# A change to a kernel

A Trainium2 kernel in Tile. Each change is traced through the code before it is run; then its result is given, and at the end why.

## The inputs

From the reference program:

~~~python
kernel_name = 'mk_gnn_resnorm_d4_gnn_r16_8f65f5'
~~~

The reference program's inputs, by name, type and shape:

~~~text
x: float32 [6250, 256]
src: int32 [106250]
dst: int32 [106250]
edge_type_16: int32 [106250]
edge_type_32: int32 [106250]
edge_weight1: float32 [106250, 1]
L0_gnn_W_l: float32 [256, 256]
L0_gnn_b_l: float32 [256]
L0_gnn_W_r: float32 [256, 256]
L0_gnn_gamma: float32 [256]
L0_gnn_beta: float32 [256]
L1_gnn_relvectors: float32 [16, 256]
L1_gnn_w_ih: float32 [768, 256]
L1_gnn_w_hh: float32 [768, 256]
L1_gnn_b_ih: float32 [768]
L1_gnn_b_hh: float32 [768]
L2_gnn_bases: float32 [8, 256, 256]
L2_gnn_w_comp: float32 [32, 8]
L3_gnn_W_qkv: float32 [256, 768]
L3_gnn_W_o: float32 [256, 256]
L3_gnn_ln1_g: float32 [256]
L3_gnn_ln1_b: float32 [256]
L3_gnn_W_i: float32 [256, 1024]
L3_gnn_W_out2: float32 [1024, 256]
L3_gnn_ln2_g: float32 [256]
L3_gnn_ln2_b: float32 [256]
~~~

## The kernel

This version passes the check below. Parts that the changes do not touch are left out, as marked.

~~~python
from contextlib import ExitStack
import numpy as np
import concourse.bass as bass
import concourse.tile as tile
from concourse import mybir
from concourse._compat import with_exitstack
F32 = mybir.dt.float32
F32R = mybir.dt.float32r
BF16 = mybir.dt.bfloat16
I32 = mybir.dt.int32
AF = mybir.ActivationFunctionType
ALU = mybir.AluOpType
# ... lines 13 to 18 stand in the diff
NP = N + 128
K = 15
LB = 48
STEP = 128 * K - LB
G = -(-E // STEP)
NSORT = 1 << 17
LASTK = -(-(E - STEP * (G - 1) + LB) // 128)
BIG = 1.0e30
CHECKED = "clamped or a node number"
def _kg(g):
    return K if g < G - 1 else LASTK
def _bc(ap, p=128):
    return bass.AP(tensor=ap.tensor, offset=ap.offset, ap=[[0, p]] + [list(s) for s in ap.ap[1:]])
class _Gnn:
    def __init__(self, ctx, tc, a):
        self.ctx, self.tc, self.nc, self.a = ctx, tc, tc.nc, a
    def setup(self):
        nc, a = self.nc, self.a
        cp = self.cp = self.ctx.enter_context(self.tc.tile_pool(name="const", bufs=1))
        dp = self.ctx.enter_context(self.tc.tile_pool(name="dram", bufs=1, space=DRAM))
        self.t1 = dp.tile([N + G * 128, 2 * D], F32, name="t1")
        self.t2 = dp.tile([NP, D], F32, name="t2")
        self.kv = dp.tile([NP, 2 * D], F32, name="kv")
        self.xq = dp.tile([NP, 4 * D], F32, name="xq")
# ... lines 43 to 45 left out
        xs = self.xstack = ExitStack()
        ep = self.ep = xs.enter_context(self.tc.tile_pool(name="early", bufs=1))
        src = self.src = ep.tile([128, G, K], I32, name="src")
        nc.sync.dma_start(src[:, 0:2], a["srcA"][:, 0:2])
        nc.sync.dma_start(src[:, 2:], a["srcA"][:, 2:])
        ngi = self.ngi = cp.tile([128, G + 1], I32, name="ngi")
        nc.scalar.dma_start(ngi, _bc(a["ng"]))
        rel = self.rel = ep.tile([128, G, K], F32, name="rel")
        iof = self.iof = cp.tile([128, 128], F32, name="iof")
        nc.gpsimd.iota(iof, pattern=[[1, 128]], base=0, channel_multiplier=0, allow_small_or_imprecise_dtypes=True)
# ... lines 56 to 58 left out
        nc.vector.tensor_tensor(self.ident, iof, iop, ALU.is_equal)
# ... lines 60 to 62 left out
        raw = cp.tile([128, G + 1], F32, name="raw")
        nc.vector.tensor_copy(raw, ngi)
        nc.vector.tensor_tensor_scan(ngf, raw, raw, 0.0, ALU.max, ALU.max)
        nc.vector.tensor_copy(ngi, ngf)
        cnt = self.cnt = cp.tile([128, G], F32, name="cnt")
        nc.vector.tensor_tensor(cnt, ngf[:, 1:], ngf[:, 0:G], ALU.subtract)
        self.msk = cp.tile([128, G], F32, name="msk")
        nc.vector.tensor_tensor(self.msk, iop[:, 0:G], cnt, ALU.is_lt)
        with self.tc.tile_pool(name="setup", bufs=1) as sp:
            dst = sp.tile([128, G, K], I32, name="dst")
            nc.scalar.dma_start(dst, a["dstA"])
            nc.vector.tensor_copy(rel, dst)
            nc.vector.tensor_tensor(rel, rel, ngf[:, 0:G, None].to_broadcast([128, G, K]), ALU.subtract)
        rows = self.rows = cp.tile([128, G], I32, name="rows")
        with self.tc.tile_pool(name="setup2", bufs=1) as sp:
            rf = sp.tile([128, G], F32, name="rf")
            df = sp.tile([128, G], F32, name="df")
            nc.gpsimd.iota(df, pattern=[[128, G]], base=N, channel_multiplier=1, allow_small_or_imprecise_dtypes=True)
            nc.vector.tensor_tensor(rf, ngf[:, 0:G], iop[:, 0:G], ALU.add)
            nc.vector.tensor_tensor(rf, rf, df, ALU.subtract)
# ... lines 83 to 97 stand in the diff
        r0 = g * n
        n = min(n, NP - r0)
        for t in (self.t1, self.t2, self.kv, self.xq):
            for c in range(0, t.shape[1], 2 * D):
                w = min(2 * D, t.shape[1] - c)
                nc.sync.dma_start(t[r0:r0 + n, c:c + w], self.z[0:n, 0:w])
        if g == 0:
            nc.sync.dma_start(self.a["out"][N:NP], self.z[:, 0:D])
    def node0(self, g):
        return self.nc.values_load(self.ngi[0:1, g:g + 1], engines=SP, min_val=0, max_val=N,
                                   skip_runtime_bounds_check_because=CHECKED)
    def gather(self, out, table, idx):
        return self.nc.gpsimd.indirect_dma_start(out=out, out_offset=None, in_=table,
                                                 in_offset=bass.IndirectOffsetOnAxis(ap=idx, axis=0))
# ... lines 112 to 131 left out
    def layer0(self, background):
# ... lines 133 to 135 left out
        with ExitStack() as ctx:
            pool = lambda n, b, **k: ctx.enter_context(tc.tile_pool(name=n, bufs=b, **k))
# ... lines 138 to 143 left out
            nc.scalar.dma_start(blb, _bc(a["bl"]))
# ... lines 145 to 150 left out
            outT = self.xg.rearrange("p g (h n) -> p g h n", h=2)
            sums = wp.tile([128, 2, G], F32, name="sums")
            c = 0
            for g in range(G):
                nr = self.node0(g)
                xt = wk.tile([128, 2, 128], F32, name="xt")
                nc.sync.dma_start(xt, a["xT"].rearrange("(h p) n -> p h n", p=128)[:, :, bass.ds(nr, 128)])
                pa = ps.tile([128, D + 1], F32, name="pa")
                for j in range(_kg(g)):
# ... lines 160 to 163 left out
                    nc.vector.tensor_scalar(S, self.iof, self.rel[:, g, j:j + 1], None, ALU.is_equal)
                    nc.tensor.matmul(pa, S, t, start=j == 0, stop=j == _kg(g) - 1)
# ... lines 166 to 174 left out
                nc.scalar.copy(mT, pt)
                po = ps.tile([128, D], F32, name="po")
                for h in range(2):
                    nc.tensor.matmul(po, xt[:, h], W[:, 2 + h], start=h == 0, stop=False)
                for h in range(2):
                    nc.tensor.matmul(po, mT[:, h], W[:, h], start=False, stop=h == 1)
                ob = wk.tile([128, D], F32, name="ob")
                nc.vector.tensor_tensor(ob, po, blb, ALU.add)
# ... lines 183 to 189 left out
                on = wk.tile([128, D], F32, name="on")
# ... lines 191 to 226 left out
            for q in range(G // B3):
                rT = wk.tile([128, 2, B3, 128], F32, name="rT", bufs=3)
# ... lines 229 to 231 left out
                ys = wk.tile([128, B3, D], F32, name="ys", bufs=3)
                mvs = sm.tile([128, B3, 2], F32, name="mvs")
                for i in range(B3):
                    g = q * B3 + i
                    nr = self.node0(g)
                    xr = wk.tile([128, D], F32, name="xr", bufs=8)
                    nc.sync.dma_start(xr, a["x"][bass.ds(nr, 128), :])
# ... lines 239 to 247 left out
                for i in range(B3):
                    g = q * B3 + i
                    xg = self.xg[:, g]
                    nc.vector.tensor_scalar(xg, ys[:, i], mvs[:, i, 0:1], mvs[:, i, 1:2], ALU.subtract, ALU.mult)
                    hl = wk.tile([128, 2, D], F32R, name="hl", bufs=6)
                    nc.scalar.copy(hl[:, 0], xg)
                    nc.vector.tensor_tensor(hl[:, 1], xg, hl[:, 0].bitcast(F32), ALU.subtract)
                    st = nc.gpsimd.indirect_dma_start(
                        out=self.t1, out_offset=bass.IndirectOffsetOnAxis(ap=self.rows[:, g:g + 1], axis=0),
# ... lines 257 to 260 left out
    def layer1(self):
        nc, tc, a = self.nc, self.tc, self.a
        with ExitStack() as ctx:
            pool = lambda n, b, **k: ctx.enter_context(tc.tile_pool(name=n, bufs=b, **k))
# ... lines 265 to 273 left out
            typ = wp.tile([128, G, K], I32, name="typ")
# ... lines 275 to 283 left out
            nc.scalar.copy(RW[0:16, 0:512], prw[0:16])
            nc.scalar.copy(RW[0:16, 512:768], prn[0:16, 0])
# ... lines 286 to 296 left out
            for g in range(G):
                nr = self.node0(g)
                kg = _kg(g)
                oh = wk.tile([128, K, 16], BF16, name="oh")
                nc.vector.tensor_tensor(oh, self.iof[:, None, 0:16].to_broadcast([128, K, 16]),
                                        typ[:, g, :, None].to_broadcast([128, K, 16]), ALU.is_equal)
                pa = ps.tile([128, D], F32, name="pa", bufs=2)
                pc = ps.tile([16, 128], F32, name="pc")
                for j in range(kg):
# ... lines 306 to 312 left out
                    nc.vector.tensor_scalar(S, self.iof, self.rel[:, g, j:j + 1], None, ALU.is_equal)
                    Sb = sp.tile([128, 128], BF16, name="Sb")
                    nc.vector.tensor_scalar(Sb, self.iof, self.rel[:, g, j:j + 1], None, ALU.is_equal)
                    for h in range(2):
                        nc.tensor.matmul(pa, S, t[:, h].bitcast(F32R), start=j == 0 and h == 0,
                                         stop=j == kg - 1 and h == 1)
                    nc.tensor.matmul(pc, oh[:, j], Sb, start=j == 0, stop=j == kg - 1)
                red = wk.tile([128, D], F32, name="red")
                nc.scalar.copy(red, pa)
                ct = cts[g % 2]
                nc.scalar.copy(ct[0:16], pc)
                h_ = self.xg[:, g]
# ... lines 325 to 330 left out
                nc.scalar.copy(T, pt)
# ... lines 332 to 351 left out
                nc.vector.tensor_tensor(y, h_, n_, ALU.subtract)
# ... lines 353 to 356 left out
                nc.vector.tensor_scalar(h_, y, mv[:, 0:1], mv[:, 1:2], ALU.subtract, ALU.mult)
                nc.sync.dma_start(self.t2[bass.ds(nr, 128), :], h_)
                self.pickers(g, ps, wk)
    def windows(self):
        nc = self.nc
        w = self.win = self.ep.tile([128, G, K], F32, name="win")
        self.wini = self.ep.tile([1, G, K], I32, name="wini")
        with self.tc.tile_pool(name="winp", bufs=1) as sp:
            wi = sp.tile([128, G, K], I32, name="wi")
            nc.scalar.dma_start(wi, _bc(self.a["first"]))
            nc.vector.tensor_copy(w, wi)
            nc.vector.tensor_tensor(w, w, self.ngf[:, 0:G, None].to_broadcast([128, G, K]), ALU.subtract)
            nc.vector.tensor_scalar(w, w, 0.0, 128.0, ALU.max, ALU.min)
            nc.vector.tensor_copy(self.wini, w[0:1])
            nc.vector.tensor_tensor(w, self.rel, w, ALU.subtract)
    def layer2(self):
        nc, tc, a = self.nc, self.tc, self.a
        self.windows()
        with ExitStack() as ctx:
            pool = lambda n, b, **k: ctx.enter_context(tc.tile_pool(name=n, bufs=b, **k))
# ... lines 377 to 384 stand in the diff
            nc.scalar.dma_start(wgt, a["wgtA"])
            wc = wp.tile([32, 8], F32, name="wc")
            nc.scalar.dma_start(wc, a["wcomp"])
            wc3 = wp.tile([32, 3, 8], BF16, name="wc3")
            for i in range(3):
                nc.vector.tensor_copy(wc3[:, i], wc)
                nc.vector.tensor_tensor(wc, wc, wc3[:, i], ALU.subtract)
            b2 = wp.tile([128, D], F32, name="b2")
# ... lines 393 to 463 stand in the diff
        with tc.tile_pool(name="sort", bufs=1) as sp, tc.tile_pool(name="sortp", bufs=2, space=PSUM) as pp:
            buf = [sp.tile([128, W], F32, name=f"sort{i}") for i in range(2)]
            ints = [b.bitcast(I32) for b in buf]
            nc.scalar.dma_start(ints[0], a["srcS"])
            nc.scalar.dma_start(ints[1], a["dstS"])
            nc.vector.tensor_scalar(ints[0], ints[0], 13, 0x40000000, ALU.logical_shift_left, ALU.bitwise_or)
            nc.vector.tensor_tensor(ints[0], ints[0], ints[1], ALU.bitwise_or)
            pi = sp.tile([128, 1], I32, name="pi")
            nc.gpsimd.iota(pi, pattern=[[0, 1]], base=0, channel_multiplier=1)
            bit = sp.tile([128, 7], I32, name="bit")
# ... lines 474 to 483 left out
            yield
# ... lines 485 to 491 left out
            def transpose():
                for q in range(W // 512):
# ... lines 494 to 496 left out
                    nc.scalar.copy(buf[1 - cur][:, q * 512:(q + 1) * 512], pt.rearrange("p a b -> p (a b)"))
            for k in range(1, 18):
# ... lines 499 to 510 left out
                yield
                m = k - 1
                if k > 10:
                    transpose()
                    cur = 1 - cur
                    yield
                    while m >= 7:
# ... lines 518 to 520 left out
                        yield
                    transpose()
                    cur = 1 - cur
                    yield
                while m >= 0:
# ... lines 526 to 528 left out
                    yield
            edge = sp.tile([1, LB], I32, name="edge")
# ... lines 531 to 533 left out
            yield from self.by_source(buf, pp)
            self.sorted = True
            while self.sorted:
                yield
    def by_source(self, buf, pp):
        nc, tc = self.nc, self.tc
        cp = self.cp
        idx = self.idx3 = cp.tile([128, G, K], I32, name="idx3")
        rel = self.rel3 = self.ep.tile([128, G, K], F32, name="rel3")
        n3i = self.n3i = cp.tile([1, G + 1], I32, name="n3i")
        step = self.step = cp.tile([128, G, K], F32, name="step")
        self.ends = cp.tile([128, G, 2, K], BF16, name="ends")
        keys = self.keys.bitcast(I32)
        at = lambda off, ap: bass.AP(tensor=keys.tensor, offset=keys.offset + off, ap=ap)
        with tc.tile_pool(name="bysrc", bufs=1) as sp:
            ef, f = (b[:, 0:G * K].rearrange("p (g j) -> p g j", g=G) for b in buf)
            ek, t = ef.bitcast(I32), f.bitcast(I32)
            nc.sync.dma_start(ek, at(0, [[K, 128], [STEP, G], [1, K]]))
            nk = sp.tile([128, G], I32, name="nk")
            nc.sync.dma_start(nk, at(LB, [[0, 128], [STEP, G]]))
            yield
# ... lines 555 to 558 left out
            yield
# ... lines 560 to 567 left out
            yield
            nc.vector.tensor_tensor(rel, ef, n3[:, 0:G, None].to_broadcast([128, G, K]), ALU.subtract)
            yield
# ... lines 571 to 573 left out
            yield
            for i, j in ((0, 0), (1, K - 1)):
                nc.vector.tensor_tensor(f, rel, rel[:, :, j:j + 1].to_broadcast([128, G, K]), ALU.not_equal)
                nc.vector.tensor_scalar(self.ends[:, :, i], f, -BIG, None, ALU.mult)
                yield
            ft = sp.tile([G, 2, 128], F32, name="ft")
            for i, j in ((0, 0), (1, K - 1)):
# ... lines 581 to 584 left out
                nc.scalar.copy(ft[:, i], pt)
# ... lines 586 to 598 left out
        yield
        self.check_sources()
    def pickers(self, g, ps, wk):
        nc = self.nc
        for q in range(4):
# ... lines 604 to 606 left out
            for i in range(n4):
                c = 4 * q + i
                nc.vector.tensor_scalar(st[:, 0, i], self.iof, self.rel3[:, g, c:c + 1], None, ALU.is_equal)
                nc.tensor.transpose(pS[:, i], st[:, 0, i], self.identb)
            nc.scalar.copy(st[:, 1, 0:n4], pS[:, 0:n4])
            nc.sync.dma_start(self.pick[g * 4 + q][:, :, 0:n4], st[:, :, 0:n4])
    def layer3(self):
# ... lines 614 to 617 left out
        with ExitStack() as ctx:
            pool = lambda n, b, **k: ctx.enter_context(tc.tile_pool(name=n, bufs=b, **k))
# ... lines 620 to 631 left out
            nc.scalar.dma_start(g2, _bc(a["ln2"][0:1]))
# ... lines 633 to 638 left out
            flat = lambda v: v.rearrange("p h j -> p (h j)")
            heads = lambda v: v.rearrange("p (h d) -> p h d", h=8)
            def row(g):
                return nc.values_load(self.n3i[0:1, g:g + 1], engines=SP, min_val=0, max_val=N,
                                      skip_runtime_bounds_check_because=CHECKED)
            def scores(g, o):
                Q = wk.tile([128, 2, D], F32, name="Q", bufs=3)
                nc.sync.dma_start(Q.rearrange("p h d -> p (h d)"), self.xq[bass.ds(row(g), 128), 2 * D:])
# ... lines 647 to 650 left out
                for q in range(NQ):
# ... lines 652 to 654 left out
                    for j in range(n4):
                        self.gather(t[:, j].rearrange("p h d -> p (h d)"), self.kv[0:N],
                                    self.idx3[:, g, 4 * q + j:4 * q + j + 1])
                    st = wk.tile([128, 4, 128], BF16, name="st", bufs=3)
                    nc.sync.dma_start(st[:, 0:n4], self.pick[g * 4 + q][:, 1, 0:n4])
                    ST = wk.tile([128, 4, 128], F32R, name="ST", bufs=3)
                    nc.scalar.copy(ST[:, 0:n4], st[:, 0:n4])
                    pr = wk.tile([128, 4, D], F32, name="pr")
                    for j2 in range(0, n4, 2):
                        n2 = min(2, n4 - j2)
                        pq = ps.tile([128, 2, D], F32, name="pq", bufs=3)
# ... lines 666 to 670 left out
                        yield
# ... lines 672 to 678 left out
                yield
            def attend(g, o, att):
# ... lines 681 to 716 left out
                late = []
                for q, t in enumerate(o["t"]):
# ... lines 719 to 732 left out
                    def add(q=q, vw=vw, n4=n4, S=S):
                        for j in range(n4):
                            c = 4 * q + j
                            nc.tensor.matmul(pa, S[:, j], vw[:, j], start=c == 0, stop=c == K - 1)
                    late = [add]
# ... lines 738 to 753 left out
            def nodes(q, att):
                y = nk.tile([128, B3, D], F32, name="y")
                mv = sm.tile([128, B3, 2], F32, name="mv")
                xs = nk.tile([128, B3, 2, D], F32, name="xs")
# ... lines 758 to 760 left out
                for i in range(B3):
# ... lines 762 to 767 left out
                    po = ps.tile([128, D], F32, name="po")
# ... lines 769 to 775 left out
                pre = nk.tile([128, 2, B3, 128], F32, name="pre")
# ... lines 777 to 786 left out
                for c in range(8):
                    pi = ps.tile([128, B3, 128], F32, name="pi")
                    for h in range(2):
                        nc.tensor.matmul(pi.rearrange("p i n -> p (i n)"), Wi[:, h, c * 128:(c + 1) * 128],
                                         pre[:, h].rearrange("p i n -> p (i n)"), start=h == 0, stop=h == 1)
                    nc.scalar.activation(u[:, c], pi, AF.Gelu)
                    yield
                y2 = nk.tile([128, B3, D], F32, name="y2")
                mv2 = sm.tile([128, B3, 2], F32, name="mv2")
                for i in range(B3):
                    po = ps.tile([128, D], F32, name="po")
                    for c in range(8):
                        nc.tensor.matmul(po, u[:, c, i], Wu[:, c], start=c == 0, stop=False)
                        if c % 4 == 3:
                            yield
                    for h in range(2):
                        nc.tensor.matmul(po[:, h * 128:(h + 1) * 128], pre[:, h, i], self.ident, start=False, stop=h == 1)
                    nc.scalar.copy(y2[:, i], po)
                    stats(y2[:, i], mv2[:, i])
                    yield
                root(mv2, 1e-12)
                mv3 = sm.tile([128, B3, 2], F32, name="mv3")
                for i in range(B3):
                    v = y2[:, i]
                    nc.vector.scalar_tensor_tensor(v, v, mv2[:, i, 0:1], g2, ALU.subtract, ALU.mult)
                    nc.vector.scalar_tensor_tensor(v, v, mv2[:, i, 1:2], xs[:, i, 1], ALU.mult, ALU.add)
                    stats(v, mv3[:, i])
                    yield
                root(mv3, 1e-5)
                for i in range(B3):
                    scale(y2[:, i], y2[:, i], mv3[:, i])
                    nc.sync.dma_start(a["out"][bass.ds(rows[i], 128), :], y2[:, i])
                    yield
            old, nodal = iter(()), iter(())
            att = None
            for g in range(G + B3 + 1):
                new = iter(())
                if g < G:
                    o = {}
                    new = scores(g, o)
                k = 0
                while True:
                    live = next(new, "end") != "end"
                    more = next(old, "end") != "end"
                    k += 1
                    for _ in range(1):
                        next(nodal, None)
                    if not live and not more:
                        break
                if g and g <= G and g % B3 == 0:
                    for _ in nodal:
                        pass
                    nodal = nodes(g // B3 - 1, att)
                if g < G:
                    if g % B3 == 0:
                        att = nk.tile([128, B3, D], F32, name="att", bufs=2)
                    old = attend(g, o, att[:, g % B3])
                else:
                    old = iter(())
            for _ in nodal:
                pass
    def note(self, col, v, op=ALU.max):
        self.nc.vector.tensor_reduce(self.bad[0:v.shape[0], col:col + 1], v, AX.XY if len(v.shape) == 3 else AX.X, ALU.max)
    def check_destinations(self):
        nc, tc = self.nc, self.tc
        W = NSORT // 128
        with tc.tile_pool(name="chk", bufs=1) as sp:
            d = sp.tile([128, W + 1], I32, name="d")
# ... lines 855 to 862 left out
            nc.vector.tensor_scalar(l, self.rel[0:1, :, 0], 0.0, None, ALU.is_equal)
            self.note(2, l)
            v = sp.tile([128, G, K], F32, name="v")
            nc.vector.tensor_tensor(v, self.rel, self.cnt[:, :, None].to_broadcast([128, G, K]), ALU.is_lt)
            w = sp.tile([128, G, K], F32, name="w")
            nc.vector.tensor_scalar(w, self.win, 15.5, None, ALU.is_gt)
            nc.vector.tensor_tensor(v, v, w, ALU.mult)
            self.note(3, v)
    def check_sources(self):
        nc, tc = self.nc, self.tc
        with tc.tile_pool(name="chk3", bufs=1) as sp:
            c = sp.tile([128, G], F32, name="c")
            nc.vector.tensor_tensor(c, self.n3[:, 1:], self.n3[:, 0:G], ALU.subtract)
# ... lines 876 to 878 left out
            nc.vector.tensor_scalar(l, self.rel3[0:1, :, 0], 0.0, None, ALU.is_equal)
            self.note(5, l)
    def verdict(self):
        nc, tc = self.nc, self.tc
        with tc.tile_pool(name="ver", bufs=1) as sp, tc.tile_pool(name="verp", bufs=1, space=PSUM) as pp:
# ... lines 884 to 891 left out
            self.verdict_i = self.cp.tile([1, 1], I32, name="verdict")
            nc.vector.tensor_copy(self.verdict_i, one)
        return nc.values_load(self.verdict_i, min_val=0, max_val=1 << 20, skip_runtime_bounds_check_because="a count")
    def general(self):
        nc, tc, a = self.nc, self.tc, self.a
        EC = -(-E // 128) * 128
        NB = -(-N // 128) * 128
# ... lines 899 to 901 left out
        with ExitStack() as ctx:
            pool = lambda n, b, **k: ctx.enter_context(tc.tile_pool(name=n, bufs=b, **k))
# ... lines 904 to 907 left out
            xs = [dp.tile([NB, D], F32, name=f"gx{i}") for i in range(3)]
# ... lines 909 to 911 left out
            nc.vector.tensor_tensor(idb, self.iof, self.iop, ALU.is_lt)
# ... lines 913 to 916 left out
            def fill(acc, v):
# ... lines 918 to 920 left out
                with tc.For_i(0, TR, 128) as i:
                    nc.sync.dma_start(acc[bass.ds(i, 128), :], z)
            def chunk(i, key):
                e = wk.tile([128, 4], I32, name="e")
                nc.sync.dma_start(e, a["edges"][bass.ds(i, 128), :])
# ... lines 926 to 928 left out
                nc.vector.tensor_copy(kb, kf.to_broadcast([128, 128]))
                pt = ps.tile([128, 128], F32, name="pt")
                nc.tensor.transpose(pt, kb, self.ident)
                M = wk.tile([128, 128], F32, name="M")
                nc.vector.tensor_scalar(M, pt, kf, None, ALU.is_equal)
# ... lines 934 to 937 left out
                nc.vector.tensor_tensor(r[:, 1:2], r[:, 1:2], kf, ALU.subtract)
                nc.vector.tensor_tensor(r[:, 1:2], r[:, 1:2], r[:, 0:1], ALU.mult)
                nc.vector.tensor_tensor(r[:, 1:2], r[:, 1:2], kf, ALU.add)
                row = wk.tile([128, 1], I32, name="row")
                nc.vector.tensor_copy(row, r[:, 1:2])
                return e, M, row
# ... lines 944 to 947 left out
            def combine(acc, row, M, v, op=ALU.add):
                w = v.shape[1]
                t = fetch(f"r{w}", acc, row, w)
                for c in range(0, w, D):
                    n = w if w < 2 * D else D
                    if c and n == w:
                        break
                    pv = ps.tile([128, n], F32, name="pv")
                    nc.tensor.matmul(pv, M, v[:, c:c + n], start=True, stop=True)
                    nc.vector.tensor_tensor(t[:, c:c + n], t[:, c:c + n], pv, ALU.add)
                put(acc, row, t)
            def put(acc, row, t):
                nc.gpsimd.indirect_dma_start(out=acc, out_offset=bass.IndirectOffsetOnAxis(ap=row, axis=0),
# ... lines 961 to 965 left out
            def rows(name, table, i, n, w):
                t = wk.tile([128, w], F32, name=name)
                nc.sync.dma_start(t[0:n], table[bass.ds(i, n), :])
# ... lines 969 to 980 left out
            def norm(y, n, eps):
                mv = self.norm_stats(wk, y[0:n], eps)
                nc.vector.tensor_scalar(y[0:n], y[0:n], mv[:, 0:1], mv[:, 1:2], ALU.subtract, ALU.mult)
# ... lines 984 to 986 left out
            with tc.For_i(0, EC, 128) as i:
                e, M, row = chunk(i, 1)
# ... lines 989 to 991 left out
                combine(accs[D + 1], row, M, v)
            Wl, Wr = load("gWl", w2(a["WlT"]), [128, 2, D]), load("gWr", w2(a["WrT"]), [128, 2, D])
            bl = load("gbl", _bc(a["bl"]), [128, D])
            gam, bet = load("ggam", _bc(a["bn"][0:1]), [128, D]), load("gbet", _bc(a["bn"][1:2]), [128, D])
            tot = wp.tile([128, 2, D], F32, name="gtot")
            nc.vector.memset(tot, 0.0)
            def sage(i, n):
# ... lines 999 to 1002 left out
                nc.vector.reciprocal(d[0:n], d[0:n])
                nc.vector.tensor_scalar(g[0:n, 0:D], g[0:n, 0:D], d[0:n], None, ALU.mult)
                gT, xT = turned("gT", g[:, 0:D], n), turned("xT", x, n)
                po = ps.tile([128, D], F32, name="po")
                product(po, list(zip(two(gT), two(Wl))) + list(zip(two(xT), two(Wr))), n)
                o = wk.tile([128, D], F32, name="o")
                nc.vector.tensor_tensor(o[0:n], po[0:n], bl[0:n], ALU.add)
# ... lines 1010 to 1017 stand in the diff
                nc.sync.dma_start(mid[bass.ds(i, n), :], o[0:n])
            blocks(sage)
            onem = wp.tile([128, 128], F32, name="onem")
            nc.vector.memset(onem, 1.0)
            mean = wp.tile([128, 2, D], F32, name="gmean")
            def total(j):
                po = ps.tile([128, D], F32, name="po")
                nc.tensor.matmul(po, onem, tot[:, j], start=True, stop=True)
                nc.vector.tensor_scalar(mean[:, j], po, 1.0 / N, None, ALU.mult)
            total(0)
            def spread(i, n):
                o = rows("o", mid, i, n, D)
                nc.vector.tensor_tensor(o[0:n], o[0:n], mean[0:n, 0], ALU.subtract)
# ... lines 1031 to 1036 left out
            def first(i, n):
                o = rows("o", mid, i, n, D)
                x = rows("x", a["x"], i, n, D)
                nc.vector.tensor_tensor(o[0:n], o[0:n], mean[0:n, 0], ALU.subtract)
# ... lines 1041 to 1046 left out
                nc.sync.dma_start(xs[0][bass.ds(i, n), :], o[0:n])
            blocks(first)
            fill(accs[D], 0.0)
            with tc.For_i(0, EC, 128) as i:
                e, M, row = chunk(i, 1)
                v = fetch("x", xs[0][0:N], self.capped(wk, e, 0), D)
                r = fetch("o", a["rel"], e[:, 2:3], D)
                nc.vector.tensor_tensor(v, v, r, ALU.add)
                combine(accs[D], row, M, v)
            Wih, Whh = load("gWih", w2(a["WihT"]), [128, 2, 3 * D]), load("gWhh", w2(a["WhhT"]), [128, 2, 3 * D])
            bih, bhh = load("gbih", _bc(a["bih"]), [128, 3 * D]), load("gbhh", _bc(a["bhh"]), [128, 3 * D])
            def gru(i, n):
                h = rows("x", xs[0], i, n, D)
# ... lines 1060 to 1063 left out
                for out, l, W, b in ((gi, rT, Wih, bih), (gh, hT, Whh, bhh)):
                    for c in range(3):
                        po = ps.tile([128, D], F32, name="po")
                        product(po, [(l[:, k], W[:, k, c * D:(c + 1) * D]) for k in range(2)], n)
                        nc.vector.tensor_tensor(out[0:n, c * D:(c + 1) * D], po[0:n], b[0:n, c * D:(c + 1) * D], ALU.add)
# ... lines 1069 to 1076 left out
                nc.vector.tensor_tensor(y[0:n], h[0:n], m, ALU.subtract)
# ... lines 1078 to 1081 left out
                nc.sync.dma_start(xs[1][bass.ds(i, n), :], y[0:n])
            blocks(gru)
            fill(accs[8 * D], 0.0)
            with tc.For_i(0, EC, 128) as i:
                e, M, row = chunk(i, 1)
                x = fetch("x", xs[1][0:N], self.capped(wk, e, 0), D)
# ... lines 1088 to 1093 left out
                combine(accs[8 * D], row, M, v)
            bas = load("gbas", a["bases"].rearrange("b (h p) o -> p b h o", p=128), [128, 8, 2, D])
            Wq = load("gWqkv", w2(a["Wqkv"]), [128, 2, 3 * D])
            def rgcn(i, n):
                z = rows("r2048", accs[8 * D], i, n, 8 * D)
                x = rows("x", xs[1], i, n, D)
                zT = turned("zT", z, n)
                po = ps.tile([128, D], F32, name="po")
                product(po, [(zT[:, 2 * b + h], bas[:, b, h]) for b in range(8) for h in range(2)], n)
                y = wk.tile([128, D], F32, name="y")
                nc.vector.scalar_tensor_tensor(y[0:n], po[0:n], 0.0, x[0:n], ALU.max, ALU.add)
                norm(y, n, 1e-5)
                nc.sync.dma_start(xs[2][bass.ds(i, n), :], y[0:n])
                yT = turned("xT", y, n)
                qkv = wk.tile([128, 3 * D], F32, name="gi")
                for c in range(3):
                    pc = ps.tile([128, D], F32, name="po")
                    product(pc, [(yT[:, k], Wq[:, k, c * D:(c + 1) * D]) for k in range(2)], n)
                    nc.vector.tensor_copy(qkv[0:n, c * D:(c + 1) * D], pc[0:n])
                nc.sync.dma_start(gk[bass.ds(i, n), :], qkv[0:n])
# ... lines 1114 to 1116 left out
            with tc.For_i(0, EC, 128) as i:
                e, M, row = chunk(i, 0)
# ... lines 1119 to 1123 left out
                nc.sync.dma_start(sc[bass.ds(i, 128), :], s)
                nc.vector.tensor_scalar(M, M, BIG, -BIG, ALU.mult, ALU.add)
                t = fetch("c8", accs[8], row, 8)
                m = wk.tile([128, 8], F32, name="m8")
                for h in range(8):
                    b = wk.tile([128, 128], F32, name="kb")
                    nc.vector.tensor_copy(b, s[:, h:h + 1].to_broadcast([128, 128]))
# ... lines 1131 to 1135 left out
                put(accs[8], row, t)
            fill(accs[D + 8], 0.0)
            with tc.For_i(0, EC, 128) as i:
                e, M, row = chunk(i, 0)
# ... lines 1140 to 1142 left out
                nc.vector.tensor_tensor(s, s, m, ALU.subtract)
                v = wk.tile([128, D + 8], F32, name="v264")
                nc.scalar.activation(v[:, D:], s, AF.Exp, scale=1.0 / 32.0 ** 0.5)
                nc.vector.tensor_tensor(heads(v[:, 0:D]), heads(k[:, 2 * D:]), v[:, D:, None].to_broadcast([128, 8, 32]), ALU.mult)
                combine(accs[D + 8], row, M, v)
            Wo, Wi = load("gWo", w2(a["Wo"]), [128, 2, D]), load("gWi", w2(a["Wi"]), [128, 2, 1024])
            Wu = load("gWu", w2(a["Wu"]), [128, 8, D])
            lns = [load(f"gln{i}", _bc(r), [128, D]) for i, r in enumerate(
                (a["lnr"][0:1], a["lnr"][1:2], a["ln2"][0:1], a["ln2"][1:2]))]
            def last(i, n):
                g = rows("g264", accs[D + 8], i, n, D + 8)
                x = rows("x", xs[2], i, n, D)
# ... lines 1155 to 1158 left out
                nc.vector.tensor_tensor(heads(o)[0:n], heads(g[:, 0:D])[0:n], d[0:n, :, None].to_broadcast([n, 8, 32]), ALU.mult)
                oT = turned("gT", o, n)
                po = ps.tile([128, D], F32, name="po")
                product(po, list(zip(two(oT), two(Wo))), n)
                p = wk.tile([128, D], F32, name="sq")
                nc.vector.tensor_tensor(p[0:n], po[0:n], x[0:n], ALU.add)
# ... lines 1165 to 1169 left out
                for c in range(4):
                    pi = ps.tile([128, D], F32, name="po")
# ... lines 1172 to 1174 left out
                po = ps.tile([128, D], F32, name="po")
                product(po, list(zip(two(uT), two(Wu))), n)
                y = wk.tile([128, D], F32, name="y")
                nc.vector.tensor_tensor(y[0:n], po[0:n], p[0:n], ALU.add)
# ... lines 1179 to 1183 left out
                nc.sync.dma_start(a["out"][bass.ds(i, n), :], y[0:n])
            blocks(last)
    def capped(self, pool, e, col):
# ... lines 1187 to 1190 left out
        i = pool.tile([128, 1], I32, name=f"capi{col}")
        nc.vector.tensor_copy(i, f)
        return i
@with_exitstack
def tile_gnn(ctx: ExitStack, tc: tile.TileContext, a: dict, stop=9):
    k = _Gnn(ctx, tc, a)
    k.setup()
    sort = k.sort()
    def background(n):
        for _ in range(n):
            next(sort, None)
# ... lines 1202 to 1207 stand in the diff
    k.sorted = False
# ... lines 1209 to 1220 stand in the diff
def _layout(x, src, dst, edge_type_16, edge_type_32, edge_weight1, **w):
    src, dst = np.asarray(src), np.asarray(dst)
    pick = STEP * np.arange(G)[:, None] + np.arange(128 * K)[None]
    def slots(v, lo, hi):
        v = np.asarray(v).reshape(-1)
        v = np.concatenate([np.full(LB, lo, v.dtype), v, np.full(STEP * G + 128 * K - E, hi, v.dtype)])
        return v[pick].reshape(G, K, 128)
    lanes = lambda s: np.ascontiguousarray(s.transpose(2, 0, 1))
# ... lines 1229 to 1250 left out
    o["edges"] = np.ascontiguousarray(np.stack([tail(src, N), tail(dst, N), tail(edge_type_16, 0), tail(edge_type_32, 0)], 1))
# ... lines 1252 to 1256 left out
    o["typB"] = np.ascontiguousarray(slots(edge_type_32, 0, 0).reshape(G, K * 128))
    o["wgtA"] = lanes(slots(edge_weight1, 0, 0))
    o["wcomp"] = g("L2_gnn_w_comp")
    o["bases"] = g("L2_gnn_bases")
# ... lines 1261 to 1281 left out
~~~

## The check

Each version is built for the chip and then run in the instruction-level simulator with its race detector on. The run must end, and the outputs must be finite and agree with the reference within bounds. A version can fail by a data race, a semaphore race, a deadlock, NaN or inf, wrong values, a read of memory that it has not written, or a refusal by the build. The simulator fills memory that was never written with NaN and refuses most reads of bytes that still belong to an earlier tile. Tile gives a tile its slot at its first write; tiles of one tag take their slots in the order in which the code first writes them, while other ready work may be reordered; a deadlock over slots is found when the kernel is built. The race detector takes semaphore waits and drains, with what follows from them, as order. Queue order serves between TensorE's matmuls and transposes, except in the row-tile case below; on another engine it does not order a compute instruction's write after an earlier compute instruction's read, whatever the distance. It also counts as data races, when nothing orders them, two engines on one PSUM bank and 32-partition quadrant, reads included; two matmuls from different row tiles of one tiling mode into one bank and quadrant; and two Pool instructions in which different Q7 cores both read or both write the same 16 partitions, the cores being counted from each operand's start partition. A wait on an engine's compute instruction covers its earlier compute instructions. Most reads of SBUF or PSUM bytes last written under another tensor's name are refused, padding included.

## Change 1, to the kernel above

~~~diff
--- before.py
+++ after.py
@@ -13,6 +13,7 @@
 AX = mybir.AxisListType
 SP = (mybir.EngineType.SP,)
 DVE = (mybir.EngineType.DVE,)
+ORDERED = {mybir.EngineType.PE, mybir.EngineType.DVE, mybir.EngineType.Activation}
 PSUM = bass.MemoryType.PSUM
 DRAM = bass.MemoryType.DRAM
 N, D, E = 6250, 256, 106250
@@ -83,15 +84,18 @@
             nc.vector.tensor_tensor(rf, rf, self.msk, ALU.mult)
             nc.vector.tensor_tensor(rf, rf, df, ALU.add)
             nc.vector.tensor_copy(rows, rf)
-        self.xg = ep.tile([128, G, D], F32, name="xg")
+        xs = self.gstack = ExitStack()
+        self.xg = xs.enter_context(self.tc.tile_pool(name="xg", bufs=1)).tile([128, G, D], F32, name="xg")
         self.z = cp.tile([128, 2 * D], F32, name="z")
         nc.vector.memset(self.z, 0.0)
         self.bad = cp.tile([128, 8], F32, name="bad")
         nc.vector.memset(self.bad, 0.0)
         self.ones = cp.tile([128, 1], F32, name="ones")
         nc.vector.memset(self.ones, 1.0)
+    def release_early(self):
+        self.xstack.close()
     def release_xg(self):
-        self.xstack.close()
+        self.gstack.close()
     def clear(self, g):
         nc = self.nc
         n = NP // G + 1
@@ -377,8 +381,12 @@
             wp, wk, sm = pool("l2w", 1), pool("l2k", 2), pool("l2m", 4)
             gp = pool("l2g", 16)
             ps = pool("l2p", 1, space=PSUM)
-            bases = wp.tile([128, 8, 2, D], F32, name="bases")
-            nc.scalar.dma_start(bases, a["bases"].rearrange("b (h p) o -> p b h o", p=128))
+            bases = wp.tile([128, 2, 8, 2, D], F32R, name="bases")
+            with tc.tile_pool(name="l2r", bufs=1) as rp:
+                raw = rp.tile([128, 8, 2, D], F32, name="raw")
+                nc.scalar.dma_start(raw, a["bases"].rearrange("b (h p) o -> p b h o", p=128))
+                nc.scalar.copy(bases[:, 0], raw)
+                nc.vector.tensor_tensor(bases[:, 1], raw, bases[:, 0].bitcast(F32), ALU.subtract)
             Wqkv = wp.tile([128, 2, 3 * D], F32, name="Wqkv")
             nc.scalar.dma_start(Wqkv, a["Wqkv"].rearrange("(h p) o -> p h o", p=128))
             wgt = wp.tile([128, G, K], F32, name="wgt")
@@ -393,71 +401,128 @@
             nc.scalar.dma_start(b2, _bc(a["ln2"][1:2]))
             zero = wp.tile([128, 1], F32, name="zero")
             nc.vector.memset(zero, 0.0)
-            NZ = 2 * 8 * 144
-            for g in range(G):
-                nr = self.node0(g)
+            ctx.enter_context(tc.manual_schedule(engines=ORDERED))
+            flat = lambda v: v.rearrange("p h b n -> p (h b n)")
+            def coefficients(g, o):
                 kg = _kg(g)
-                _, ws = nc.values_load_multi_w_load_instructions(
+                t32 = wk.tile([32, K * 128], I32, name="t32")
+                nc.sync.dma_start(t32, _bc(a["typB"][g:g + 1], 32))
+                _, o["ws"] = nc.values_load_multi_w_load_instructions(
                     self.wini[0:1, g, 0:kg], engines=DVE, min_val=0, max_val=128,
                     skip_runtime_bounds_check_because=CHECKED)
-                t32 = wk.tile([32, K * 128], I32, name="t32")
-                nc.sync.dma_start(t32, _bc(a["typB"][g:g + 1], 32))
-                oT = wk.tile([32, K * 128], BF16, name="oT")
+                for _ in range(5):
+                    yield
+                z = o["z"] = wk.tile([128, 2, 8, 144], F32, name="z")
+                for h in range(2):
+                    nc.scalar.copy(flat(z[:, h:h + 1]), zero.to_broadcast([128, 8 * 144]))
+                    yield
+                oT = wk.tile([32, K * 128], BF16, name="oT", bufs=1)
                 nc.vector.tensor_scalar(oT, t32, self.iop[0:32, 0:1], None, ALU.is_equal)
+                yield
                 pcf = ps.tile([128, K, 3, 8], F32, name="pcf")
                 for j in range(kg):
                     nc.tensor.matmul(pcf[:, j], oT[:, j * 128:(j + 1) * 128], wc3.rearrange("p c b -> p (c b)"),
                                      start=True, stop=True)
+                o16 = wk.tile([128, K, 16], F32, name="o16")
+                nc.vector.tensor_tensor(o16, self.iof[:, None, 0:16].to_broadcast([128, K, 16]),
+                                        self.win[:, g, :, None].to_broadcast([128, K, 16]), ALU.is_equal)
+                yield
                 cf = wk.tile([128, K, 8], F32, name="cf")
                 nc.vector.tensor_reduce(cf[:, 0:kg], pcf[:, 0:kg].rearrange("p j c b -> p j b c"), AX.X, ALU.add)
                 nc.vector.tensor_tensor(cf[:, 0:kg], cf[:, 0:kg],
                                         wgt[:, g, 0:kg, None].to_broadcast([128, kg, 8]), ALU.mult)
-                o16 = wk.tile([128, K, 16], F32, name="o16")
-                nc.vector.tensor_tensor(o16, self.iof[:, None, 0:16].to_broadcast([128, K, 16]),
-                                        self.win[:, g, :, None].to_broadcast([128, K, 16]), ALU.is_equal)
-                S8 = wk.tile([128, K, 8, 16], F32, name="S8")
-                nc.vector.tensor_tensor(S8[:, 0:kg], o16[:, 0:kg, None, :].to_broadcast([128, kg, 8, 16]),
-                                        cf[:, 0:kg, :, None].to_broadcast([128, kg, 8, 16]), ALU.mult)
-                z = wk.tile([128, 2, 8, 144], F32, name="z")
-                nc.scalar.copy(z.rearrange("p h b n -> p (h b n)"), zero.to_broadcast([128, NZ]))
-                for j in range(kg):
+                yield
+                S8 = o["S8"] = wk.tile([128, K, 8, 16], F32, name="S8")
+                for j in range(0, kg, 5):
+                    n = min(5, kg - j)
+                    nc.vector.tensor_tensor(S8[:, j:j + n], o16[:, j:j + n, None, :].to_broadcast([128, n, 8, 16]),
+                                            cf[:, j:j + n, :, None].to_broadcast([128, n, 8, 16]), ALU.mult)
+                    yield
+            def edges(g, o):
+                z, late = o["z"], []
+                for j in range(_kg(g)):
                     t = gp.tile([128, D], F32, name="t")
                     self.gather(t, self.t2[0:N], self.src[:, g, j:j + 1])
-                    pz = ps.tile([128, 2, 8, 16], F32, name="pz", bufs=3)
+                    pz = ps.tile([128, 2, 8, 16], F32, name="pz", bufs=4)
                     for h in range(2):
                         nc.tensor.matmul(pz[:, h], t[:, h * 128:(h + 1) * 128],
-                                         S8[:, j].rearrange("p b n -> p (b n)"), start=True, stop=True)
-                    zw = z[:, :, :, bass.ds(ws[j], 16)]
-                    nc.vector.tensor_tensor(zw, zw, pz, ALU.add)
+                                         o["S8"][:, j].rearrange("p b n -> p (b n)"), start=True, stop=True)
+                    for f in late:
+                        f()
+                    def add(j=j, pz=pz):
+                        zw = z[:, :, :, bass.ds(o["ws"][j], 16)]
+                        nc.vector.tensor_tensor(zw, zw, pz, ALU.add)
+                    late = [add]
+                    yield
+                late[0]()
+            def combine(g, o):
+                z = o["z"]
+                o["row"] = self.node0(g)
+                o["x"] = wk.tile([128, D], F32, name="x")
+                nc.sync.dma_start(o["x"], self.t2[bass.ds(o["row"], 128), :])
+                zs = wk.tile([128, 2, 2, 8, 128], F32R, name="zs", bufs=1)
                 po = ps.tile([128, D], F32, name="po")
-                for b in range(8):
-                    for h in range(2):
-                        nc.tensor.matmul(po, z[:, h, b, 0:128], bases[:, b, h], start=b + h == 0, stop=b + h == 8)
-                xg = self.xg[:, g]
+                for h in range(2):
+                    nc.scalar.copy(zs[:, 0, h], z[:, h, :, 0:128])
+                    for b in (0, 4):
+                        nc.vector.tensor_tensor(zs[:, 1, h, b:b + 4], z[:, h, b:b + 4, 0:128],
+                                                zs[:, 0, h, b:b + 4].bitcast(F32), ALU.subtract)
+                        yield
+                c = 0
+                for h in range(2):
+                    for b in range(8):
+                        for i, j in ((0, 0), (0, 1), (1, 0)):
+                            nc.tensor.matmul(po, zs[:, i, h, b], bases[:, j, b, h], start=c == 0, stop=c == 47)
+                            c += 1
+                            if c % 5 == 0:
+                                yield
+                o["po"] = po
+            def tables(g, o):
+                nr = o["row"]
                 y = wk.tile([128, D], F32, name="y")
-                nc.vector.scalar_tensor_tensor(y, po, 0.0, xg, ALU.max, ALU.add)
+                nc.vector.scalar_tensor_tensor(y, o["po"], 0.0, o["x"], ALU.max, ALU.add)
                 mv = self.norm_stats(sm, y, 1e-5)
                 xq = wk.tile([128, 4, D], F32, name="xq")
                 nc.vector.tensor_scalar(xq[:, 0], y, mv[:, 0:1], mv[:, 1:2], ALU.subtract, ALU.mult)
+                yield
                 pt = ps.tile([128, 2, 128], F32, name="pt")
                 for h in range(2):
                     nc.tensor.transpose(pt[:, h], xq[:, 0, h * 128:(h + 1) * 128], self.ident)
                 T = wk.tile([128, 2, 128], F32, name="T")
                 nc.scalar.copy(T, pt)
+                yield
+                nc.vector.tensor_tensor(xq[:, 1], xq[:, 0], b2, ALU.add)
                 pk = ps.tile([128, 2 * D], F32, name="pk")
                 for h in range(2):
                     nc.tensor.matmul(pk, T[:, h], Wqkv[:, h, D:], start=h == 0, stop=h == 1)
+                    yield
                 pq = ps.tile([128, D], F32, name="pt")
                 for h in range(2):
                     nc.tensor.matmul(pq, T[:, h], Wqkv[:, h, 0:D], start=h == 0, stop=h == 1)
                 kv = wk.tile([128, 2 * D], F32, name="kv")
                 nc.scalar.copy(kv, pk)
-                nc.vector.tensor_tensor(xq[:, 1], xq[:, 0], b2, ALU.add)
+                nc.sync.dma_start(self.kv[bass.ds(nr, 128), :], kv)
+                yield
                 qh = xq[:, 2:4].bitcast(F32R)
                 nc.scalar.copy(qh[:, 0], pq)
                 nc.vector.tensor_tensor(qh[:, 1], pq, xq[:, 2], ALU.subtract)
-                nc.sync.dma_start(self.kv[bass.ds(nr, 128), :], kv)
                 nc.sync.dma_start(self.xq[bass.ds(nr, 128), :], xq.rearrange("p h d -> p (h d)"))
+                yield
+            os = [{} for _ in range(G + 1)]
+            for _ in coefficients(0, os[0]):
+                pass
+            tab = iter(())
+            for g in range(G + 1):
+                new = edges(g, os[g]) if g < G else iter(())
+                com = combine(g - 1, os[g - 1]) if g else iter(())
+                pre = coefficients(g + 1, os[g + 1]) if g + 1 < G else iter(())
+                while True:
+                    live = [next(i, "end") != "end" for i in (new, com, tab, pre)]
+                    if not any(live):
+                        break
+                tab = tables(g - 1, os[g - 1]) if g else iter(())
+            for _ in tab:
+                pass
     def sort(self):
         nc, tc, a = self.nc, self.tc, self.a
         W = NSORT // 128
@@ -1010,8 +1075,8 @@
                 s = wk.tile([128, D], F32, name="sq")
                 nc.vector.tensor_tensor(s[0:n], o[0:n], o[0:n], ALU.mult)
                 nc.vector.tensor_reduce(d[0:n], s[0:n], AX.X, ALU.add)
+                nc.vector.tensor_scalar(d[0:n], d[0:n], 1e-24, None, ALU.max)
                 nc.scalar.activation(d[0:n], d[0:n], AF.Sqrt)
-                nc.vector.tensor_scalar(d[0:n], d[0:n], 1e-12, None, ALU.max)
                 nc.vector.reciprocal(d[0:n], d[0:n])
                 nc.vector.tensor_scalar(o[0:n], o[0:n], d[0:n], None, ALU.mult)
                 nc.vector.tensor_tensor(tot[0:n, 0], tot[0:n, 0], o[0:n], ALU.add)
@@ -1202,6 +1267,8 @@
     background(1)
     k.layer0(lambda: background(4))
     if stop == 0:
+        k.release_xg()
+        k.release_early()
         return tc.nc.sync.dma_start(a["out"][0:N], k.t1[0:N, 0:D])
     while not k.sorted:
         background(1)
@@ -1209,12 +1276,16 @@
     background(1)
     k.layer1()
     if stop == 1:
+        k.release_xg()
+        k.release_early()
         return tc.nc.sync.dma_start(a["out"][0:N], k.t2[0:N])
+    k.release_xg()
     k.layer2()
     if stop == 2:
+        k.release_early()
         return tc.nc.sync.dma_start(a["out"][0:N], k.xq[0:N, 0:D])
     k.check_destinations()
-    k.release_xg()
+    k.release_early()
     k.layer3()
     with tc.If(k.verdict() > 0):
         k.general()
~~~

### Trace

1. Hunks in order.
- Hunk 1 adds `ORDERED`, a set of three engine types.
- Hunk 2 moves `xg` (58,368 bytes per partition) from `ep` to its own pool on `gstack`, and splits the release in two.
- Hunk 3 makes `bases` `[128, 2, 8, 2, D]` F32R, through a temporary `raw`.
- Hunk 4 rewrites the layer2 loop as four generators, `coefficients`, `edges`, `combine` and `tables`, under `manual_schedule`. `pz` goes from 3 to 4 buffers and `oT` from 2 to 1; `x` (2) and `zs` (1) are new.
- Hunk 5 clamps before `Sqrt` in `general`.
- Hunks 6 and 7 place the new releases in `tile_gnn`.

2. Constants. STEP = 15·128 − 48 = 1872. 106250/1872 is 56.8, so G = 57. LASTK = ceil((106250 − 104832 + 48)/128) = ceil(1466/128) = 12. Groups 0 to 55 have kg = 15 and group 56 has kg = 12.

3. Pool nesting. `ep` opens, then the `xg` pool on `gstack`, then the sort generator's pools. `while self.sorted: yield` sits inside the sort pools, and `k.sorted = False` followed by `background(1)` ends them before `layer1()`. `release_xg()` then closes the upper pool and `release_early()` closes `ep` after `check_destinations`. The order is last in, first out. `win` and `wini` go into `ep`, which is still open in layer2.

4. Does anything read `xg` after its release? The old `xg = self.xg[:, g]` in layer2 is gone; `combine` reads `self.t2[bass.ds(o["row"], 128), :]` instead. layer1 wrote `h_` there with `nc.sync.dma_start(self.t2[bass.ds(nr, 128), :], h_)`, after `clear` wrote zeros. Rows past a group's count now hold the next group's true values instead of this group's leftovers. The outputs for those rows are overwritten by the next group's stores to `kv` and `xq`, and Tile orders the dynamic-offset stores to one tensor. The highest row is N + 128 = NP, inside the table. Values are finite and written.

5. SBUF space, as a difference from the passing layer2. Added: `bases` +16,384, `raw` +16,384 while its pool is open, `zs` 2·2·8·128·4 = +16,384, and `x` +2,048, in all 51,200. Removed: `xg` 58,368 and one `oT` of 3,840, in all 62,208. The peak falls by 11,008 bytes even if `raw` is stacked on everything.

6. PSUM. `pcf` is 15·24·4 = 1440 bytes, one bank. `pz` is 1024 bytes each and padded, four banks. `po`, `pt` and `pk` (2048 bytes) take one each. The sum is 8 of 8. The sort's PSUM pool is closed (step 3), as is layer1's. It fits with nothing spare.

7. F32R operands. `nc.scalar.copy(bases[:, 0], raw)` writes the high part, and VectorE writes `raw` minus its F32 view into `bases[:, 1]`. `zs` is built alike from `z[:, h, :, 0:128]`. Both matmul operands, `zs[:, i, h, b]` `[128,128]` and `bases[:, j, b, h]` `[128,256]`, are F32R, fully written and contiguous. The pairs (0,0), (0,1), (1,0) leave out only low times low. The 2·8·3 = 48 matmuls have `start=c == 0` and `stop=c == 47`, so one group covers all. `po` owns its bank, so the `first_mm` clears of the interleaved `pz`, `pcf` or `pk` groups cannot reach its bits; by the PSUM page of the Trainium skill a clear covers one bank only. The old `stop=b + h == 8` is replaced cleanly.

8. Generator loop by hand, g = 0. `coefficients(0)` runs to its end first. Trip 0: `edges(0)` with `coefficients(1)`; `com` and `tab` are empty. At its end `tab` stays `iter(())`. Trip 1: `edges(1)`, `combine(0)`, `coefficients(2)`; then `tab = tables(0)`. Trip 57: `new` empty, `combine(56)`, `tables(55)`. After the loop `tables(56)` is drained. Every group passes each stage once. A yield gives None, which differs from "end", so no generator is cut short.

9. Can program order on three engines deadlock over `z` (two slots)? In trip g, `coefficients(g+1)` spends rounds 1 to 5 on the load and the waiting yields, and writes `z(g+1)` in rounds 6 and 7. It needs the slot of `z(g-1)`. `combine(g-1)` reads that in rounds 1 to 4: high copies in 1 and 3, subtractions in 1 to 4. All readers stand before the writer in the code, so the wait points backward. Closed.

10. `zs` (one slot): `combine(g-1)` has its matmuls in rounds 5 to 14 of trip g; the next `zs` is written in round 1 of trip g+1. The trip ends only when all four generators end. Closed.

11. `po` (one slot): `tables(g-2)` reads `o["po"]` in round 1 of trip g. `combine(g-1)` calls `ps.tile` earlier in that round, but its first matmul is in round 5, and a slot is taken at the first write. `x(g-1)` may load while `x(g-2)` is live, since it has two slots. Had the matmuls begun in round 1, VectorE's read would have stood behind the write; they do not.

12. The `pt` tag, used by `pt` and `pq`: transposes and the T copy in round 2, `pq` written in round 5, read by ACT and VectorE in round 6. `pk` is written in rounds 3 and 4, copied in round 5. `pcf` is written in round 9 and reduced in round 10. `oT` with one slot is written in round 8, read by matmuls in round 9, and next written a trip later. All waits point backward.

13. `edges`: matmul j into `pz`, then the add of j−1 through default arguments `j=j, pz=pz`. At j = 4 the slot of `pz(0)` is needed and its add was issued in round 2. `late[0]()` issues the last add before the trip ends, ahead of `combine(g)`. With kg = 12, `S8` is written in slices 0:5, 5:10, 10:12 and read for j < 12 only. `S8(g+1)` takes the slot whose matmul readers ended in trip g−1.

14. The offset registers. `o["ws"]` for group g+1 is loaded in round 1 of trip g while group g's fifteen are still used, so about 30 VectorE values are live instead of 15. The skill does not give a register count. Each add takes its own group's list, so the values are right; `ds` ends at 128 + 16 = 144, the width of `z`. Whether the builder has registers for 30 stays a residual risk.

15. Races. TensorE, VectorE, ScalarE and DMA accesses go through tiles, so Tile emits the waits; `manual_schedule` alters order only. `pq` is read by ScalarE and VectorE from one bank, which the tracker serialises. `t32`, `kv` and `xq` each have two slots and DMA partners issued in code order. GpSimd still only issues gathers, into 16 slots.

16. `general`: `max(d, 1e-24)` before `Sqrt` equals a clamp of the root at 1e-12. `d[0:n]` was just written by the reduce, and no new operand is introduced.

17. Weighing. No fault follows from the printed lines. The riskiest access is the single `po` bank shared between successive groups; it closes because `tables` reads `o["po"]` in round 1 and the next matmul to `po` comes after four yields of `combine`. The full PSUM and the doubled register lifetime leave a smaller risk of refusal. The version is forecast to pass.

Verdict before the run: it passes the check (chance of passing: 83 in 100).

### Result

The version passed the check.

## Why change 1 passed

A near version deadlocked:

~~~text
DeadlockException: Deadlock detected!
Tile x_25215 (needed by I-25216, InstDMACopy from kernel.py::461) is waiting for a slot of tag 'x' (without tag= or offset=, a tile's tag is its name) of pool 'l2k' (bufs=2); all of that tag's slots are held by x_24699, x_24943.
Tile t32_25231 (needed by I-25232, InstDMACopy from kernel.py::409) is waiting for a slot of tag 't32' (without tag= or offset=, a tile's tag is its name) of pool 'l2k' (bufs=2); all of that tag's slots are held by t32_24705, t32_24959.
[cut]
~~~

From that version to this one:

~~~diff
--- before.py
+++ after.py
@@ -411,5 +411,6 @@
                     self.wini[0:1, g, 0:kg], engines=DVE, min_val=0, max_val=128,
                     skip_runtime_bounds_check_because=CHECKED)
-                yield
+                for _ in range(5):
+                    yield
                 z = o["z"] = wk.tile([128, 2, 8, 144], F32, name="z")
                 for h in range(2):
~~~

The tightest place is the `z` tag, two slots under `manual_schedule(engines=ORDERED)`. ScalarE is in `ORDERED`, so it issues in code order.

In trip g, `coefficients(g+1)` writes `z` by `nc.scalar.copy(flat(z[:, h:h + 1]), ...)`. That needs the slot of `z(g-1)`, which `combine(g-1)` reads on ScalarE in rounds 1 and 3 and on VectorE in rounds 1 to 4. `for _ in range(5): yield` puts the new writes in rounds 6 and 7, after every reader, so each wait points backward.

With one `yield` in the near version, the first write came in round 2. It waited for `z(g-1)`, while the ScalarE copy `zs[:, 0, 1]` of round 3, one of its readers, stood behind it on the same engine. This is possible first in trip 1, with `z(2)` and `z(0)`.

The printed part of the message, which is cut, names `x` and `t32`, not `z`. These are likely downstream: `x` is read by `tables` and `t32` by the `oT` comparison, neither of which proceeds once the ordered queues are stuck, while SP keeps loading until two slots are full. The rule comes from the code and the message: a slot wait must not stand ahead of its own release on an ordered engine.

On a chip. No chip run of this version is shown, and a pass in the simulator leaves that open.

The trace in hindsight. Step 9 decided it: readers of `z(g-1)` in rounds 1 to 4, writer in rounds 6 and 7; recounted, these hold. So do the 48 matmuls in rounds 5 to 14, the eight banks and the 11,008 bytes.

Step 17 names `po` as the riskiest access. The near run points to `z` instead; for `po`, writer and reader sit on TensorE and VectorE, so step 11's early-matmul case alone shows no same-engine cycle (not run).

The pass settles step 14's doubt over about 30 live VectorE values and the full PSUM of step 6. Step 4's remark on `clear` rested on left-out call sites.

To carry over. When generators are interleaved under a fixed engine order, count for each two-slot tag the round of the new tile's first write and of the old tile's last reader on the same engine; here the delay before `z` outlasts `combine`'s reads.
